# A change to a kernel

A Trainium2 kernel in raw Bass. Each change is traced through the code before it is run; then its result is given, and at the end why.

## The inputs

From the reference program:

~~~python
kernel_name = 'mk_decoder_postln_d4_seqx_r8_6c4b97'
~~~

The reference program's inputs, by name, type and shape:

~~~text
x: float32 [128, 64, 128]
ctx_1024: float32 [128, 64, 128]
itok_Bx1xSx1_0_63: int32 [128, 1, 64, 1]
mask_BxS2_ik0: int32 [128, 64]
L0_attn_wq: float32 [128, 128]
L0_attn_wk: float32 [128, 128]
L0_attn_wv: float32 [128, 128]
L0_attn_wo: float32 [128, 128]
L0_xattn_q_norm_w: float32 [8]
L0_xattn_k_norm_w: float32 [8]
L0_xattn_proj_w: float32 [128, 128]
L0_xattn_proj_b: float32 [128]
L0_ffn_router_weight: float32 [128, 8]
L0_ffn_w1: float32 [8, 128, 352]
L0_ffn_w2: float32 [8, 176, 128]
L1_attn_Wq: float32 [1024, 128]
L1_attn_Wk: float32 [256, 128]
L1_attn_Wv: float32 [256, 128]
L1_attn_Wo: float32 [128, 1024]
L1_xattn_Wq: float32 [128, 128]
L1_xattn_bq: float32 [128]
L1_xattn_Wk: float32 [128, 128]
L1_xattn_bk: float32 [128]
L1_xattn_Wv: float32 [128, 128]
L1_xattn_bv: float32 [128]
L1_xattn_Wo: float32 [128, 128]
L1_xattn_bo: float32 [128]
L1_ffn_in_proj_w: float32 [384, 128]
L1_ffn_in_proj_b: float32 [384]
L1_ffn_out_proj_w: float32 [128, 128]
L1_ffn_out_proj_b: float32 [128]
L1_ffn_ln1_g: float32 [128]
L1_ffn_ln1_b: float32 [128]
L1_ffn_ln2_g: float32 [128]
L1_ffn_ln2_b: float32 [128]
L1_ffn_w_group: float32 [128, 4]
L1_ffn_b_group: float32 [4]
L1_ffn_w_expert: float32 [4, 128, 2]
L1_ffn_b_expert: float32 [4, 2]
L1_ffn_w1: float32 [8, 128, 256]
L1_ffn_b1: float32 [8, 256]
L1_ffn_w2: float32 [8, 256, 128]
L1_ffn_b2: float32 [8, 128]
L2_attn_Wq: float32 [128, 128]
L2_attn_bq: float32 [128]
L2_attn_Wk: float32 [128, 128]
L2_attn_bk: float32 [128]
L2_attn_Wv: float32 [128, 128]
L2_attn_bv: float32 [128]
L2_attn_Wo: float32 [128, 128]
L2_attn_bo: float32 [128]
L2_xattn_Wq: float32 [128, 128]
L2_xattn_bq: float32 [128]
L2_xattn_Wk: float32 [128, 128]
L2_xattn_bk: float32 [128]
L2_xattn_Wv: float32 [128, 128]
L2_xattn_bv: float32 [128]
L2_xattn_Wo: float32 [128, 128]
L2_xattn_bo: float32 [128]
L2_ffn_ln_scale: float32 [128]
L2_ffn_ln_bias: float32 [128]
L2_ffn_attn_w: float32 [128, 128]
L2_ffn_attn_b: float32 [128]
L2_ffn_gate_w: float32 [8, 128]
L2_ffn_w1: float32 [8, 128, 512]
L2_ffn_b1: float32 [8, 512]
L2_ffn_w2: float32 [8, 512, 128]
L2_ffn_b2: float32 [8, 128]
L2_ffn_next_w: float32 [128, 128]
L2_ffn_next_b: float32 [128]
L3_attn_norm1_w: float32 [128]
L3_attn_Wx: float32 [128, 128]
L3_attn_Wy: float32 [128, 128]
L3_attn_conv_w: float32 [4, 128]
L3_attn_conv_b: float32 [128]
L3_attn_Wi: float32 [128, 128]
L3_attn_Wa: float32 [128, 128]
L3_attn_lam: float32 [128]
L3_attn_Wo: float32 [128, 128]
L3_attn_norm2_w: float32 [128]
L3_attn_Wg: float32 [128, 512]
L3_attn_Wu: float32 [128, 512]
L3_attn_Wd: float32 [512, 128]
L3_xattn_ln_q_w: float32 [128]
L3_xattn_ln_q_b: float32 [128]
L3_xattn_w_q: float32 [128, 128]
L3_xattn_b_q: float32 [128]
L3_xattn_ln_k_w: float32 [128]
L3_xattn_ln_k_b: float32 [128]
L3_xattn_w_k: float32 [128, 128]
L3_xattn_b_k: float32 [128]
L3_xattn_ln_v_w: float32 [128]
L3_xattn_ln_v_b: float32 [128]
L3_xattn_w_v: float32 [128, 128]
L3_xattn_b_v: float32 [128]
L3_xattn_ln_o_w: float32 [128]
L3_xattn_ln_o_b: float32 [128]
L3_xattn_w_o: float32 [128, 128]
L3_xattn_b_o: float32 [128]
L3_ffn_W_r: float32 [128, 128]
L3_ffn_W_k: float32 [128, 128]
L3_ffn_W_v: float32 [128, 128]
L3_ffn_mu_r: float32 [128]
L3_ffn_mu_k: float32 [128]
~~~

## The kernel

This version passes the check below. Parts that the changes do not touch are left out, as marked.

~~~python
from contextlib import ExitStack
import numpy as np
import concourse.bass as bass
from concourse import mybir
NB, SEQ, D = 128, 64, 128
HEADS, HD = 16, 8
P = 128
TOK = NB * SEQ
TILES = TOK // P
PAIRS = TILES // 2
BATCH = 512
NBATCH = TOK // BATCH
KVH, GD = 4, 64
HP, HQ = HEADS // 2, HEADS // 4
# ... lines 15 to 32 left out
class Signal:
    def __init__(self, ctx, nc, name):
        self.sem, self.base = ctx.enter_context(nc.semaphore(name)), 0
# ... lines 36 to 38 left out
        self.ctx, self.nc = ctx, nc
# ... lines 40 to 42 left out
    def advance(self, given, when=True):
        for name, n in given.items():
            if when:
                self[name].base += n
def after(count):
    return not isinstance(count, int) or count > 0
def pace(eng, S):
    eng.sem_inc(S["paced"].sem, 1)
class Memory(ExitStack):
# ... lines 52 to 54 left out
    def sb(self, name, shape, dt=F32):
        return self.enter_context(self.nc.sbuf_tensor(f"{self.layer}_{name}", shape, dt))
    def pb(self, name, shape, dt=F32):
        return self.enter_context(self.nc.psum_tensor(f"{self.layer}_{name}", shape, dt))
# ... lines 59 to 61 left out
        self.ok = i is not None or 0 <= c < n
        self.t = c if i is None else i * 4 + c
        self.par = c % 2
# ... lines 65 to 90 left out
def build(nc, io, out):
    ctx = ExitStack()
    with ctx:
        S = Signals(ctx, nc)
        def sb(name, shape, dt=F32):
            return ctx.enter_context(nc.sbuf_tensor(name, shape, dt))
        def pb(name, shape, dt=F32):
            return ctx.enter_context(nc.psum_tensor(name, shape, dt))
        X = sb("X", [P, TILES, D])
# ... lines 100 to 118 left out
        KB = sb("KB", [P, 2, HQ, 4, SEQ])
# ... lines 120 to 155 left out
        S.advance(dict(zeroed=1))
        def attention(L, q, k, v, o, qs=None, ks=None, gq=None, gqs=None, gk=None, gks=None, bq=None, bqs=None, bk=None, bks=None, bo=None,
# ... lines 158 to 160 left out
            CS = mem.sb("CS", [P, 2, 2, D])
            XR = mem.sb("XR", [P, 2, 2, D])
# ... lines 163 to 169 left out
            QK = mem.sb("QK", [P, 2, 2, 2 * P])
            KT, QT = QK[:, :, 0, :], QK[:, :, 1, :]
            VS = mem.sb("VS", [P, 2, 4, D]) if tables is not None else None
            PR = mem.sb("PR", [P, 2, HEADS, SEQ])
            PT = mem.sb("PT", [P, 2, HP, P])
            mx = mem.sb("mx", [P, 2, HEADS])
            rden = mem.sb("rden", [P, 2, HP, 2])
            ON = mem.sb("ON", [P, 2, D])
            OT = mem.sb("OT", [P, 2, P])
            RB = mem.sb("RB", [P, 2, 2, D])
# ... lines 180 to 185 stand in the diff
            OL = mem.sb("OL", [P, 2, D])
            SQ, Q4, Q2, Q1, MS = (mem.sb(n, [P, 2, HEADS * 2 * w]) for n, w in (("SQ", 8), ("Q4", 4), ("Q2", 2), ("Q1", 1), ("MS", 1))) if tally else [None] * 5
            MC = mem.sb("MC", [P, 2, HEADS * 2]) if tally else None
            psS = mem.pb("psS", [P, 4, 2 * HQ, SEQ])
            psP = mem.pb("psP", [P, 2, 4, P])
            psF = mem.pb("psF", [P, 512])
            psB = mem.pb("psB", [P, 512])
            psO, psOT, psJ = psB[:, 0:HP * VW], psP[:, 0, 0, :], psP[:, 1, 0, :]
            psSH = psS[:, :, 0:HQ, :]
            scale = HD ** -0.5
            MORE = (TILES - FIRST_X) // MORE_X
            e = 1 if ln_o else 0
            late = 1 if ks is None and not keymask else 0
            by_rows = tables is not None
            turn_c = cross and norm is not None and not by_rows
            raw = cross and norm != "ln" and not by_rows
            zero = zeros[:, 0:1]
            heads4 = lambda ap: ap.rearrange("p (r b) k -> p r b k", r=4)
            def made(eng, name, n):
                if after(n):
                    eng.wait_ge(S[name].sem, S[name].base + n)
            src = (CR if norm is None else CT) if cross else XT
            srcv = (CR if raw else CT) if cross else XT
            bias_row = rowx[:, 0, :] if ln_o else bo
            def parity_wait(eng, name, K, each):
                if K.i is None and K.c < 0:
                    return
                n = K.c // 4 if K.i is None else K.i + K.c // 4
                eng.wait_ge(S[f"{name}{K.u}"].sem, S[f"{name}{K.u}"].base + (n + 1) * each)
            def parity_sem(name, K):
                return S[f"{name}{K.u}"].sem
            def xrow(t):
                return X[:, t, :] if isinstance(t, int) else X[:, bass.ds(t, 1), :].rearrange("p a d -> p (a d)")
# ... lines 219 to 221 left out
            drain = 6 + e + late + (1 if affine is not None else 0) + (3 if tally else 0)
            with nc.Block() as block:
                @block.sync
                def _(sp):
                    def slot(T):
                        more = (T.c + 5) // 2
                        if arrive and T.i is None and T.par == 1 and 0 <= more < MORE:
                            tiles = slice(FIRST_X + more * MORE_X, FIRST_X + (more + 1) * MORE_X)
                            sp.dma_start(X[:, tiles, :], x_rows[:, tiles, :]).then_inc(S["rows_rest"].sem, 16)
# ... lines 231 to 241 stand in the diff
                            else:
# ... lines 243 to 248 stand in the diff
                            sp.dma_start(MI[:, N.u, :], io["mask"][bass.ds(N.p * 256, 256)].partition_broadcast(P)).then_inc(parity_sem("mask_in", N), 16)
                        if by_rows and N.ok:
                            made(sp, "o_v", N.p - 1)
                            for a in range(2):
                                pace(sp, S)
                                sp.dma_start(VS[64 * a:64 * a + 64, N.u, :, :], io["ctx"][bass.ds(N.p * 256, 256), :].rearrange("(s k) d -> k s d", s=4)).then_inc(parity_sem("ctx_in", N), 16)
                        if raw and N.ok:
                            made(sp, "f_v", N.p - 1)
                            pace(sp, S)
                            sp.dma_start(CR[:, N.u, :], io["ctxT"][:, bass.ds(N.p * 256, 256)]).then_inc(parity_sem("ctx_in", N), 16)
                    long_pipeline(sp, slot, drain, 12 if tally else 8)
                    if arrive:
                        sp.dma_start(W[:, FIRST_W:, :], io["W"][:, FIRST_W:, :]).then_inc(S["weights_rest"].sem, 16)
                        sp.dma_start(row[:, :, :], io["row"].partition_broadcast(P)).then_inc(S["weights_rest"].sem, 16)
                        sp.dma_start(angles[:, :, :], io["angles"]).then_inc(S["weights_rest"].sem, 16)
                        sp.wait_ge(S["weights_rest"].sem, S["weights_rest"].base + 48)
                @block.gpsimd
                def _(g):
                    def normalise(N, dst, src_, st, between, done):
# ... lines 268 to 270 left out
                        else:
                            nc.gpsimd.tensor_tensor(dst, src_, st[:, bass.ds(N.t, 2), 0:1].to_broadcast([P, 2, D]), ALU.subtract).then_inc(between.sem, 1)
                            g.wait_ge(between.sem, between.base + N.p + 1)
                            nc.gpsimd.tensor_tensor(dst, dst, st[:, bass.ds(N.t, 2), 1:2].to_broadcast([P, 2, D]), ALU.mult).then_inc(done.sem, 1)
                    def rope_rows(N):
                        pair = lambda ap: ap.rearrange("p (t d) -> p t d", t=2)
                        table = lambda n: tables[:, n, :].unsqueeze(1).to_broadcast([P, 2, D])
                        both = (CS[:, N.u], X[:, bass.ds(N.t, 2), :])
                        parity_wait(g, "rows_in", N, 16)
                        made(g, "ctx_normed", N.p)
                        made(g, "xs", N.p)
                        pace(g, S)
                        for n, rows in ((1, both[1]), (0, both[0])):
                            nc.gpsimd.tensor_tensor(pair(RA[:, n, 0]), rows, table(2 - 2 * n), ALU.mult).then_inc(S["rope_parts"].sem, 1)
                            for k in range(2):
                                m = nc.gpsimd.tensor_tensor(pair(RA[:, n, 1])[:, :, k:D:2], rows[:, :, 1 - k:D:2], table(3 - 2 * n)[:, :, k:D:2], ALU.mult)
                            m.then_inc(S["rope_parts"].sem, 1)
                        for n in (1, 0):
                            made(g, "rope_parts", 4 * N.p + 4 - 2 * n)
                            nc.gpsimd.tensor_tensor(RA[:, n, 0], RA[:, n, 0], RA[:, n, 1], ALU.add).then_inc(S["rope_sums"].sem, 1)
                        made(g, "f_k", N.p - 1)
                        for n, dst, st, done in ((1, XS, stat, "xs"), (0, CN, stat2, "ctx_normed")):
                            made(g, "rope_sums", 2 * N.p + 2 - n)
                            pace(g, S)
# ... lines 295 to 300 stand in the diff
                        nc.gpsimd.tensor_tensor(SQ[:, n, :].rearrange("p (t d) -> p t d", t=2), src_, src_, ALU.mult).then_inc(S[tally_].sem, 1)
                        for k, (a, b) in enumerate(((SQ, Q4), (Q4, Q2), (Q2, Q1))):
                            made(g, tally_, 4 * p + k + 1)
                            pair = a[:, n, :].rearrange("p (g h w) -> p g h w", g=2 * HEADS, h=2)
                            nc.gpsimd.tensor_tensor(b[:, n, :].rearrange("p (g w) -> p g w", g=2 * HEADS), pair[:, :, 0, :], pair[:, :, 1, :], ALU.add).then_inc(S[tally_].sem, 1)
                        made(g, tally_, 4 * p + 4)
                        made(g, read, p - 1)
                        pace(g, S)
                        nc.gpsimd.tensor_scalar(dst, Q1[:, n, :], 1.0 / HD, RMS_EPS, ALU.mult, ALU.add).then_inc(S[done].sem, 1)
                    def slot(T):
# ... lines 311 to 317 left out
                        F = T - 6 - e - late
                        U = F - 1
                        if U.par == 1 and U.ok and affine is not None:
                            rows = X[:, bass.ds(U.p * 2, 2), :]
                            made(g, "out_rows", U.p + 1)
                            pace(g, S)
                            nc.gpsimd.tensor_tensor(rows, rows, affine[0].unsqueeze(1).to_broadcast([P, 2, D]), ALU.mult).then_inc(S["scaled"].sem, 1)
                            made(g, "scaled", U.p + 1)
                            pace(g, S)
                            nc.gpsimd.tensor_tensor(rows, rows, affine[1].unsqueeze(1).to_broadcast([P, 2, D]), ALU.add)
                        if F.par == 1 and F.ok:
                            made(g, "stats", F.t + 1)
                            made(g, "out_rows", F.p - 1)
                            nc.gpsimd.tensor_tensor(rs[:, F.u, 0, :], mv[:, F.u, :, 1], eps[:, 0:2], ALU.add).then_inc(S["var_eps"].sem, 1)
                            made(g, "var_eps", F.p + 1)
                            nc.gpsimd.tensor_tensor(rs[:, F.u, 1, :], rs[:, F.u, 0, :], half[:, 0:2], ALU.pow).then_inc(S["rstd"].sem, 1)
                        N = T + 2
                        if T.par == 0 and N.ok and ks is not None:
                            made(g, "o_k", N.p + 1)
                            parity_wait(g, "keys_in", N - 4, 16 * HQ)
                            nc.gpsimd.tensor_tensor(KT[:, N.u], RA[:, 0, 0], RA[:, 0, 1], ALU.add).then_inc(S["k_roped"].sem, 1)
                        K = T + 1
                        if T.par == 1 and K.ok and qs is not None:
# ... lines 341 to 346 stand in the diff
                        if T.par == 0 and N.ok and by_rows:
                            rope_rows(N)
                        if T.par == 0 and N.ok and not by_rows:
                            if turn_c:
                                parity_wait(g, "rows_in", N, 16)
                                made(g, "f_tc", N.p - 1)
                                normalise(N, CN[:, N.u], CS[:, N.u], stat2, S["ctx_centred"], S["ctx_normed"])
                            made(g, "f_tx", N.p - 1)
                            xin = X[:, bass.ds(N.t, 2), :]
                            if norm == "ln":
                                nc.gpsimd.tensor_tensor(XS[:, N.u], xin, stat[:, bass.ds(N.t, 2), 1:2].to_broadcast([P, 2, D]), ALU.mult).then_inc(S["xs"].sem, 1)
                            elif norm:
                                normalise(N, XS[:, N.u], xin, stat, None, S["xs"])
                            else:
# ... lines 361 to 370 stand in the diff
                            mean_squares(Z.p, CS[:, Z.u], 0, MC[:, Z.u, :], "stat_root", "means")
                        if tally and T.par == 1 and Y.ok:
                            made(g, "out_rows", Y.p + 1)
                            mean_squares(Y.p, X[:, bass.ds(Y.p * 2, 2), :], 1, MS[:, Y.u, :], "stat2_root", "means2")
                    long_pipeline(g, slot, drain, 12 if tally else 8)
                @block.tensor
                def _(pe):
                    def fill_tx(M):
                        made(pe, "xs", M.p + 1)
                        made(pe, "o_tc" if turn_c else "o_q", M.p + 1 if turn_c else M.p)
# ... lines 381 to 383 left out
                    def fill_tc(M):
                        made(pe, "ctx_normed", M.p + 1)
# ... lines 386 to 389 left out
                    def fill_rows(N):
# ... lines 391 to 396 left out
                        m.then_inc(S["f_k"].sem, 1)
# ... lines 398 to 412 left out
                    def scores(T):
                        made(pe, "q_roped" if qs is not None else "o_k" if by_rows else "o_q", T.p + 1)
                        parity_wait(pe, "keys_in", T, 16 * HQ)
# ... lines 416 to 434 left out
                        m.then_inc(S["scores"].sem, 1)
# ... lines 436 to 446 left out
                    def slot(T):
# ... lines 448 to 457 left out
                        K = T + 1
# ... lines 459 to 503 left out
                    long_pipeline(pe, slot, drain, 12 if tally else 8)
                @block.scalar
                def _(act):
# ... lines 507 to 510 left out
                    def slot(T):
# ... lines 512 to 517 left out
                        if T.par == 0 and N.ok and by_rows:
                            made(act, "f_k", N.p + 1)
                            made(act, "scores", 2 * N.p - 2)
                            parity_wait(act, "keys_in", N - 4, 16 * HQ)
                            nc.scalar.activation(QK[:, N.u].rearrange("p c t -> p (c t)"), psF[:, :], ACT.Copy).then_inc(S["o_k"].sem, 1)
                        if T.par == 0 and N.ok and ks is None and not keymask and not by_rows:
                            made(act, "f_k", N.p + 1)
                            parity_wait(act, "keys_in", N - 4, 16 * HQ)
                            nc.scalar.activation(KT[:, N.u, :], psF[:, 0:256], ACT.Identity, bias=bk if bk is not None else zero).then_inc(S["o_k"].sem, 1)
                        K = T + 1
                        if T.par == 1 and K.ok and qs is None and not by_rows:
                            made(act, "f_q", K.p + 1)
                            made(act, "scores", 2 * K.p - 2)
                            nc.scalar.activation(QT[:, K.u, :], psF[:, 0:256], ACT.Identity, bias=bq if bq is not None else zero).then_inc(S["o_q"].sem, 1)
# ... lines 532 to 537 left out
                        if T.par == 0 and T.ok:
# ... lines 539 to 543 left out
                            for a in range(2):
                                if by_rows:
# ... lines 546 to 549 left out
                            m.then_inc(S["o_v"].sem, 1)
                        M = T + 3
                        if T.par == 1 and M.ok and not by_rows:
                            if turn_c:
                                made(act, "f_tc", M.p + 1)
                                made(act, "f_k" if raw else "f_v", M.p - 1)
                                nc.scalar.activation(CT[:, M.u, :], psF[:, 0:256], ACT.Copy).then_inc(S["o_tc"].sem, 1)
                            else:
                                rows_of_x(M)
                        if T.ok:
                            made(act, "shifted", T.t + 1)
# ... lines 561 to 566 stand in the diff
                    def rope_parts(N, filled, done, parts, tab, n, roped):
                        made(dv, filled, N.p + 1)
                        made(dv, roped, N.p)
                        by_seq = lambda ap: ap.rearrange("p (s k) -> p s k", s=4)
                        for j, (vec, op) in enumerate(parts):
                            table = rope[:, tab + j, :].unsqueeze(1).to_broadcast([P, 4, SEQ])
                            m = nc.vector.scalar_tensor_tensor(by_seq(RA[:, n, j]), by_seq(psF[:, 256 * j:256 * j + 256]), vec, table, op, ALU.mult)
                        m.then_inc(S[done].sem, 1)
                    def part(g_, b_):
                        return (g_, ALU.mult) if g_ is not None else (b_ if b_ is not None else zero, ALU.add)
                    def maximum(T):
                        if T.ok:
                            made(dv, "scores", T.t + 1)
                            nc.vector.tensor_reduce(heads4(mx[:, T.par, :].unsqueeze(2))[:, :, :, 0], psSH, AX, ALU.max).then_inc(S["maxed"].sem, 1)
                    def inputs(T):
                        N, K = T + 2, T + 1
                        if T.par == 0 and N.ok:
                            if ks is not None:
                                rope_parts(N, "f_k", "o_k", (part(gk, bk), part(gks, bks)), ck, 0, "k_roped")
                            elif keymask:
                                made(dv, "f_k", N.p + 1)
                                made(dv, "mask_used", N.p + 1)
                                parity_wait(dv, "keys_in", N - 4, 16 * HQ)
                                nc.vector.scalar_tensor_tensor(KT[:, N.u, :], psF[:, 0:256], bk, MF[:, N.u, :], ALU.add, ALU.mult).then_inc(S["o_k"].sem, 1)
                        if T.par == 1 and K.ok and qs is not None:
                            rope_parts(K, "f_q", "o_q", (part(gq, bq), part(gqs, bqs)), cq, 1, "q_roped")
                    def shift(T):
                        if T.ok:
                            made(dv, "maxed", T.t + 1)
                            made(dv, "turned_b", T.t - 1)
                            nc.vector.tensor_tensor(heads4(PR[:, T.par]), psSH, heads4(mx[:, T.par, :].unsqueeze(2)).to_broadcast([P, 4, HQ, SEQ]), ALU.subtract).then_inc(S["shifted"].sem, 1)
                    def small(T):
# ... lines 599 to 603 left out
                        if H.ok:
                            made(dv, "bn", H.t + 1)
                            pace(nc.vector, S)
                            nc.vector.bn_aggr(mv[:, H.u, H.par, :], st6[:, H.par, :]).then_inc(S["stats"].sem, 1)
                        if A.ok:
                            made(dv, "recip", A.t + 1)
                            made(dv, "o_ready" if ln_o else "o_turned", A.t - 1)
                            nc.vector.tensor_tensor(ON[:, A.par, :].rearrange("p (b h d) -> p b h d", h=2, d=HD),
                                                    o3[:, :, 0:2 * HD].rearrange("p b (h d) -> p b h d", h=2),
                                                    rden[:, A.par].unsqueeze(3).to_broadcast([P, HP, 2, HD]), ALU.mult).then_inc(S["normed"].sem, 1)
                        if J.ok:
# ... lines 615 to 618 left out
                            res = XR[:, J.u, J.par, :] if bias_row is not None else xrow(J.t)
                            nc.vector.tensor_tensor(RB[:, J.u, J.par, :], psJ, res, ALU.add).then_inc(S["res"].sem, 1)
# ... lines 621 to 623 left out
                        if J.ok:
                            made(dv, "res", J.t + 1)
                            made(dv, "stats", J.t - 1)
                            nc.vector.bn_stats(st6[:, J.par, :], RB[:, J.u, J.par, :]).then_inc(S["bn"].sem, 1)
# ... lines 628 to 631 left out
                        if ln_o and B.ok:
                            made(dv, "o_rstd", B.t + 1)
                            made(dv, "o_turned", B.t - 1)
                            nc.vector.tensor_scalar(OL[:, B.par, :], ON[:, B.par, :], mvo[:, B.par, 0:1], rso[:, B.par, 1:2], ALU.subtract, ALU.mult).then_inc(S["o_ready"].sem, 1)
                        if ln_o and A.ok:
                            made(dv, "o_bn", A.t + 1)
                            pace(nc.vector, S)
                            nc.vector.bn_aggr(mvo[:, A.par, :], st6o[:, A.par, :]).then_inc(S["o_stats"].sem, 1)
                    def slot(T):
                        if late:
                            small(T)
                            maximum(T)
                        else:
                            maximum(T)
                            inputs(T)
                        shift(T)
                        if not late:
                            small(T)
# ... lines 650 to 659 stand in the diff
                                pace(dv, S)
                                nc.vector.reciprocal(st[:, bass.ds(V_.p * 2, 2), :].rearrange("p t h -> p (t h)"), mean[:, V_.u, :]).then_inc(S[rooted].sem, 1)
                        M = T + 3
                        if T.par == 1 and M.ok and keymask:
# ... lines 664 to 670 stand in the diff
                                     "recip", "ot", "o_turned", "proj", "res", "bn", "stats"), TILES))
            S.advance(dict(keys_in0=8 * HQ * PAIRS, keys_in1=8 * HQ * PAIRS))
            S.advance(dict.fromkeys(("q_roped",), PAIRS), qs is not None)
            S.advance(dict.fromkeys(("k_roped",), PAIRS), ks is not None)
            S.advance(dict.fromkeys(("xres",), PAIRS), bias_row is not None)
            S.advance(dict(mask_used=PAIRS, mask_in0=8 * PAIRS, mask_in1=8 * PAIRS), keymask)
            S.advance(dict(ctx_in0=8 * PAIRS, ctx_in1=8 * PAIRS), raw)
            S.advance(dict(rows_in0=8 * PAIRS, rows_in1=8 * PAIRS, ctx_normed=PAIRS, f_tc=PAIRS, o_tc=PAIRS), turn_c)
            S.advance(dict(scaled=PAIRS), affine is not None)
            S.advance(dict(rows_rest=16 * MORE, weights_rest=48), arrive)
            S.advance(dict(ctx_centred=PAIRS), norm == "ln" and cross)
            S.advance(dict(rows_in0=8 * PAIRS, rows_in1=8 * PAIRS, squares=4 * PAIRS, squares2=4 * PAIRS, means=PAIRS, means2=PAIRS, stat_root=PAIRS, stat2_root=PAIRS), tally)
            S.advance(dict.fromkeys(("o_sum", "o_bn", "o_stats", "o_eps", "o_rstd", "o_ready"), TILES), ln_o)
            mem.close()
        def store():
            with nc.Block() as block:
                @block.sync
                def _(sp):
                    sp.dma_start(out.rearrange("(t p) d -> p t d", p=P), X[:, :, :]).then_inc(S["stored"].sem, 16)
# ... lines 690 to 721 left out
        def routed_experts(L, top, weights, router, bias=None, XO=None, later=None):
# ... lines 723 to 775 left out
            nb = mem.sb("nb", [P, 2, TB])
# ... lines 777 to 789 left out
            def made(eng, name, n):
                if n > 0:
                    eng.wait_ge(S[name].sem, S[name].base + n)
# ... lines 793 to 799 left out
            with nc.Block() as block:
                @block.sync
                def _(sp):
                    n = 3 if gated else 4
                    sp.dma_start(RW[:, :], io[router]).then_inc(S["router_in"].sem, 16)
                    sp.dma_start(TAB[:, :], io[f"rtab{top}"].partition_broadcast(P)).then_inc(S["router_in"].sem, 16)
                    sp.dma_start(TRI32[:, :], io["tri"]).then_inc(S["router_in"].sem, 16)
                    if not gated:
                        sp.dma_start(RBI[:, :], io[bias].partition_broadcast(P)).then_inc(S["router_in"].sem, 16)
# ... lines 809 to 825 left out
                    def expert(J):
# ... lines 827 to 829 left out
                        sp.dma_start(WB[:, J % 4, :], io[weights][bass.ds(which, P), :]).then_inc(S[WEIGHTS_IN[J % 4]].sem, 16)
                    def side_rows(b):
# ... lines 832 to 836 left out
                        sp.dma_start(CH[:, b % 2, :, :], io["ctx"][b * BATCH:(b + 1) * BATCH, :].rearrange("(t p) d -> p t d", p=P)).then_inc(S[name].sem, 16)
# ... lines 838 to 853 left out
                def _(g):
                    for p in parts:
                        for t in range(part_tile[p], part_tile[p + 1]):
                            if t % GT == 0:
                                made(g, "scanned", t // GT + 1)
                            for k in range(top):
                                nc.gpsimd.indirect_dma_start(out=sorted_x[p][:, :], out_offset=bass.IndirectOffsetOnAxis(ap=IDX[:, k, t:t + 1], axis=0),
                                                             in_=X[:, t, :], in_offset=None).then_inc(S[f"scattered{p}"].sem, 16)
                            if (t + 1) % TB == 0:
                                made(g, f"scattered{p}", 16 * top * (t + 1 - part_tile[p]))
                    def root(b):
                        made(g, "stats", b + 1)
                        made(g, "out_rows", b - 1)
                        nc.gpsimd.tensor_tensor(rt[:, 0, b % 2, 0, :], ag[:, 0, b % 2, :, 1], eps[:, 0:TB], ALU.add).then_inc(S["var_eps"].sem, 1)
                        made(g, "var_eps", b + 1)
                        nc.gpsimd.tensor_tensor(rt[:, 0, b % 2, 1, :], rt[:, 0, b % 2, 0, :], half[:, 0:TB], ALU.pow).then_inc(S["rstd"].sem, 1)
                    for p in parts:
# ... lines 871 to 876 left out
                        for b in range(lo, hi):
                            made(g, "mix", b - 3)
                            for t in range(b * TB, (b + 1) * TB):
                                for k in range(top):
                                    nc.gpsimd.indirect_dma_start(out=YG[:, b % 4, k, t % TB, :], out_offset=None, in_=sorted_y[p][:, :],
                                                                 in_offset=bass.IndirectOffsetOnAxis(ap=IDY[:, k, t:t + 1], axis=0)).then_inc(S[GATHERED[b % 4]].sem, 16)
# ... lines 883 to 959 left out
                def _(act):
# ... lines 961 to 981 left out
                    def root(n, b):
                        made(act, ("stats", "in_stats")[n], b + 1)
                        made(act, ("xn", "normed")[n], b - 1)
                        nc.scalar.activation(rt[:, n, b % 2, 0, :], ag[:, n, b % 2, :, 1], ACT.Sqrt, bias=eps[:, 0:1]).then_inc(S[("in_rstd", "rstd")[n]].sem, 1)
                    def tail(b):
                        C_ = b - (1 if gated else 2)
                        if C_ >= 0:
# ... lines 989 to 992 left out
                            m.then_inc(S["out_rows"].sem, 1)
# ... lines 994 to 999 left out
                    for J in range(BLOCKS):
                        if J + 1 < BLOCKS:
                            rows(J + 1)
                        for c in range(2):
# ... lines 1004 to 1008 left out
                            else:
                                made(act, "expert", J - 1)
                                nc.scalar.activation(G[:, J % 2, c, :], psH[:, c, :], ACT.Relu, bias=WB[:, J % 4, 512 + c:513 + c]).then_inc(S["g_ready"].sem, 1)
# ... lines 1012 to 1020 left out
                def _(dv):
# ... lines 1022 to 1029 left out
                    def choose_pair(g_):
# ... lines 1031 to 1034 left out
                        nc.vector.tensor_tensor(ex, lg, over(MG[:, 0, :], 8), ALU.subtract).then_inc(S["maxed"].sem, 1)
# ... lines 1036 to 1182 left out
                    def tail_pair(b):
                        A, B_ = b, b - 1
                        if 0 <= B_ < HERE:
                            made(dv, "rstd", B_ + 1)
                            made(dv, "out_rows", B_ - 1)
                            nc.vector.scalar_tensor_tensor(nb[:, B_ % 2, :], ag[:, 0, B_ % 2, :, 0], -1.0, rt[:, 0, B_ % 2, 1, :], ALU.mult, ALU.mult).then_inc(S["normed"].sem, 1)
# ... lines 1189 to 1199 left out
                    def tail_one(b):
# ... lines 1201 to 1214 left out
                        if C_ >= 0:
                            made(dv, "h_rstd", C_ + 1)
                            nc.vector.scalar_tensor_tensor(nb[:, C_ % 2, :], ag[:, 1, C_ % 2, :, 0], -1.0, rt[:, 1, C_ % 2, 1, :], ALU.mult, ALU.mult).then_inc(S["normed"].sem, 1)
# ... lines 1218 to 1273 left out
        class LateRows:
# ... lines 1275 to 1289 left out
            def made(self, eng, name, n):
                if n > 0:
                    eng.wait_ge(S[name].sem, S[name].base + n)
            def fetch(self, g, T):
# ... lines 1294 to 1301 left out
                for k in range(2):
                    nc.gpsimd.indirect_dma_start(out=self.YG[:, j % 4, k, :], out_offset=None, in_=self.sorted_y[t >= self.edge][:, :],
                                                 in_offset=bass.IndirectOffsetOnAxis(ap=self.IDY[:, k, t:t + 1], axis=0)).then_inc(S[f"gathered{j % 4}"].sem, 16)
# ... lines 1305 to 1313 left out
            def mix(self, dv, T):
                j, a, b = self.tile(T, 0), self.tile(T, 1), self.tile(T, 3)
                if j is not None:
# ... lines 1317 to 1319 left out
                    nc.vector.scalar_tensor_tensor(self.ACC[:, j % 4, :], self.YG[:, j % 4, 0, :], self.gate[:, 0, t:t + 1], X[:, t, :], ALU.mult, ALU.add).then_inc(S["own"].sem, 1)
# ... lines 1321 to 1327 left out
                if b is not None:
                    self.made(dv, "in_rstd", b + 1)
                    self.made(dv, "late_rows", b - 3)
                    nc.vector.scalar_tensor_tensor(self.nb[:, b % 4:b % 4 + 1], self.ag[:, b % 4, 0:1], -1.0, self.rt[:, b % 4, 1:2], ALU.mult, ALU.mult).then_inc(S["late_shift"].sem, 1)
# ... lines 1332 to 1334 left out
            def rows(self, act, T):
# ... lines 1336 to 1339 left out
                nc.scalar.activation(X[:, TILES - LATER + j, :], self.ACC[:, j % 4, :], ACT.Identity, scale=self.rt[:, j % 4, 1:2], bias=self.nb[:, j % 4:j % 4 + 1]).then_inc(S["late_rows"].sem, 1)
# ... lines 1341 to 1352 left out
        def row_root(B, ag, rt):
            nc.gpsimd.wait_ge(S["stats"].sem, S["stats"].base + B.b + 1)
            nc.gpsimd.tensor_tensor(rt[:, B.u, 0, :], ag[:, B.u, :, 1], eps[:, 0:TB], ALU.add).then_inc(S["var_eps"].sem, 1)
            nc.gpsimd.wait_ge(S["var_eps"].sem, S["var_eps"].base + B.b + 1)
            nc.gpsimd.tensor_tensor(rt[:, B.u, 1, :], rt[:, B.u, 0, :], half[:, 0:TB], ALU.pow).then_inc(S["rstd"].sem, 1)
        def row_out(B, src, ag, rt):
            nc.vector.wait_ge(S["rstd"].sem, S["rstd"].base + B.b + 1)
# ... lines 1360 to 1362 left out
            m.then_inc(S["out_rows"].sem, 1)
# ... lines 1364 to 1392 left out
        def expert_blocks():
# ... lines 1394 to 1401 left out
            RB = mem.sb("RB", [P, 2, TB, D])
# ... lines 1403 to 1408 left out
            def made(eng, name, n):
                if after(n):
                    eng.wait_ge(S[name].sem, S[name].base + n)
            def mask_in(B):
                return S["side_in1"] if B.u else S["side_in0"]
            with nc.Block() as block:
                @block.sync
                def _(sp):
                    def slot(B):
                        if B.c == -1 and B.i is None:
                            sp.dma_start(B2[:, :], io["b2c"]).then_inc(S["weights_in"].sem, 16)
                            sp.dma_start(cellq[:, :], io["cellT"]).then_inc(S["weights_in"].sem, 16)
                        if B.ok:
                            made(sp, "expert", B.b - 1)
                            got = (S["w_in0"] if B.u == 0 else S["w_in1"]).sem
                            sp.dma_start(B1[:, B.u, :], io["b1c"][bass.ds(B.e * P, P), :]).then_inc(got, 16)
                            sp.dma_start(W1[:, B.u, :], io["w1c"][bass.ds(B.e * D, D), :]).then_inc(got, 16)
                            sp.dma_start(W2[:, B.u, :, :], io["w2c"][bass.ds(B.e * FC * D, FC * D), :].rearrange("(c p) d -> p c d", p=P)).then_inc(got, 16)
# ... lines 1427 to 1433 left out
                def _(g):
                    def slot(B):
                        N, E = B + 1, B - 2
                        if N.ok:
                            made(g, "turned", N.b - 1)
                            nc.gpsimd.tensor_copy(XS[:, N.u], X[:, N.rows, :]).then_inc(S["xs"].sem, 1)
# ... lines 1440 to 1490 left out
                def _(act):
                    def slot(B):
                        A = B - 1
                        if B.ok:
                            made(act, "turned", B.b + 1)
                            made(act, "attn", B.b - 1)
                            nc.scalar.activation(XNT[:, B.u, :], psN[:, :], ACT.Identity, scale=C("L2g"), bias=C("L2b")).then_inc(S["xnt_out"].sem, 1)
                        if A.ok:
                            made(act, "next", A.b + 1)
                            made(act, "back", A.b - 1)
                            nc.scalar.activation(F[:, A.u, :], psF[:, :], ACT.Gelu, bias=C("L2fnb")).then_inc(S["next_out"].sem, 1)
                        if B.ok:
                            made(act, "expert", B.b - 1)
                            for c in range(FC):
                                made(act, "hidden", FC * B.b + c + 1)
                                nc.scalar.activation(H[:, B.u, c, :], psH[:, c % 2, :], ACT.Gelu, bias=B1[:, B.u, c:c + 1]).then_inc(S["gelu"].sem, 1)
                    deep_micros(act, slot)
                @block.vector
                def _(dv):
                    def slot(B):
# ... lines 1511 to 1525 left out
                        if A.ok:
# ... lines 1527 to 1530 left out
                            nc.vector.tensor_scalar(EO[:, A.u, :], psE[:, :], B2[:, bass.ds(A.e, 1)], None, ALU.add).then_inc(S["expert_out"].sem, 1)
# ... lines 1532 to 1536 left out
                        if E.ok:
                            made(dv, "back", E.b + 1)
                            made(dv, "out_rows", E.b - 1)
                            nc.vector.tensor_tensor(RB[:, E.u], psB[:, :].rearrange("p (t d) -> p t d", d=D), X[:, E.rows, :], ALU.add).then_inc(S["res"].sem, 1)
# ... lines 1541 to 1552 left out
                        if A.ok:
                            dv.wait_ge(mask_in(A).sem, mask_in(A).base + 32 * (A.e + 1))
                            made(dv, "side_made", A.b)
                            nc.vector.tensor_tensor(KEEP[:, :, :], MK[:, A.u, :, :], cellq[:, A.rows].unsqueeze(2).to_broadcast([P, TB, SEQ]), ALU.not_equal).then_inc(S["mask_keep"].sem, 1)
                            made(dv, "mask_keep", A.b + 1)
                            nc.vector.scalar_tensor_tensor(maskk[:, A.rows, :], KEEP[:, :, :], NEG, causal[:, :].unsqueeze(1).to_broadcast([P, TB, SEQ]), ALU.mult, ALU.add).then_inc(S["side_made"].sem, 1)
# ... lines 1559 to 1563 left out
        def channel_mix():
# ... lines 1565 to 1571 left out
            RG, RB = mem.sb("RG", [P, 2, TB, D]), mem.sb("RB", [P, 2, TB, D])
# ... lines 1573 to 1576 left out
            def made(eng, name, n):
                if after(n):
                    eng.wait_ge(S[name].sem, S[name].base + n)
# ... lines 1580 to 1597 left out
                            nc.gpsimd.tensor_copy(XS[:, M.u], X[:, M.rows, :]).then_inc(S["xs"].sem, 1)
# ... lines 1599 to 1603 left out
                            nc.gpsimd.tensor_tensor(RB[:, A.u], RB[:, A.u], X[:, A.rows, :], ALU.add).then_inc(S["res"].sem, 1)
# ... lines 1605 to 1671 left out
        def recurrent_block():
# ... lines 1673 to 1684 left out
            YB, XC, RG, IG = (mem.sb(n, [P, 2, BATCH]) for n in ("YB", "XC", "RG", "IG"))
# ... lines 1686 to 1691 left out
            RB = mem.sb("RB", [P, 2, TB, D])
# ... lines 1693 to 1699 left out
            def made(eng, name, n):
                if after(n):
                    eng.wait_ge(S[name].sem, S[name].base + n)
# ... lines 1703 to 1922 left out
                            nc.vector.tensor_tensor(RB[:, E.u], rows4(psK[:, :]), H1[:, E.u], ALU.add).then_inc(S["res"].sem, 1)
# ... lines 1924 to 1985 left out
        def grouped_attention(later):
# ... lines 1987 to 1991 left out
            QT = mem.sb("QT", [P, 2, QC, 2 * P])
            KT = mem.sb("KT", [P, 2, 2, 2 * P])
# ... lines 1994 to 1997 left out
            RB, st, ag, rs = mem.sb("RB", [P, 2, D]), mem.sb("st", [P, 2, 6]), mem.sb("ag", [P, 2, 2]), mem.sb("rs", [P, 2, 2])
# ... lines 1999 to 2002 left out
            scale = GD ** -0.5
# ... lines 2004 to 2027 left out
                        eng.wait_ge(S["scores"].sem, S["scores"].base + 2 * N.p - 2)
# ... lines 2029 to 2031 left out
                        eng.wait_ge(S["scores"].sem, S["scores"].base + 2 * N.p - 2)
# ... lines 2033 to 2056 left out
                            nc.gpsimd.tensor_copy(XS[:, N.u], X[:, bass.ds(N.t, 2), :]).then_inc(S["xs"].sem, 1)
# ... lines 2058 to 2060 left out
                                g.wait_ge(S["out_rows"].sem, S["out_rows"].base + A.t - 1)
                            nc.gpsimd.tensor_tensor(rs[:, A.par, 0:1], ag[:, A.par, 1:2], eps[:, 0:1], ALU.add).then_inc(S["var_eps"].sem, 1)
                            g.wait_ge(S["var_eps"].sem, S["var_eps"].base + A.t + 1)
                            nc.gpsimd.tensor_tensor(rs[:, A.par, 1:2], rs[:, A.par, 0:1], half[:, 0:1], ALU.pow).then_inc(S["rstd"].sem, 1)
# ... lines 2065 to 2074 left out
                            pe.wait_ge(S["xs"].sem, S["xs"].base + N.p + 1)
# ... lines 2076 to 2112 left out
                            m.then_inc(S["scores"].sem, 1)
# ... lines 2114 to 2128 left out
                                pe.wait_ge(S["res"].sem, S["res"].base + A.t)
# ... lines 2130 to 2178 left out
                            dv.wait_ge(S["scores"].sem, S["scores"].base + T.t + 1)
# ... lines 2180 to 2203 left out
                            dv.wait_ge(S["rstd"].sem, S["rstd"].base + E.t + 1)
                            nc.vector.tensor_scalar(X[:, bass.ds(E.t, 1), :].rearrange("p a d -> p (a d)"), RB[:, E.par, :],
                                                    ag[:, E.par, 0:1], rs[:, E.par, 1:2], ALU.subtract, ALU.mult).then_inc(S["out_rows"].sem, 1)
# ... lines 2207 to 2209 left out
                                dv.wait_ge(S["out_rows"].sem, S["out_rows"].base + A.t - 1)
                            nc.vector.tensor_tensor(RB[:, A.par, :], psJ, X[:, bass.ds(A.t, 1), :].rearrange("p a d -> p (a d)"), ALU.add).then_inc(S["res"].sem, 1)
                            dv.wait_ge(S["res"].sem, S["res"].base + A.t + 1)
# ... lines 2213 to 2278 left out
def kernel(**inputs):
# ... lines 2280 to 2282 left out
    T = lambda n: a[n].T
# ... lines 2284 to 2352 left out
    io = {n: nc.dram_tensor("in_" + n, v.shape, mybir.dt.from_np(v.dtype), kind="ExternalInput").ap() for n, v in arrays.items()}
    out = nc.dram_tensor("out", (TOK, D), F32, kind="ExternalOutput").ap()
    build(nc, io, out)
    res = run_bass_kernel_spmd(nc, [{"in_" + n: v for n, v in arrays.items()}], core_ids=[0])
    return res.results[0]["out"].reshape(NB, SEQ, D)
~~~

## The check

Each version is built for the chip and then run in the instruction-level simulator with its race detector on. The run must end, and the outputs must be finite and agree with the reference within bounds. A version can fail by a data race, a semaphore race, a deadlock, NaN or inf, wrong values, a read of memory that it has not written, or a refusal by the build. The simulator fills memory that was never written with NaN and refuses most reads of bytes that still belong to an earlier tile.

## Change 1, to the kernel above

~~~diff
--- before.py
+++ after.py
@@ -180,6 +180,7 @@
             st6 = mem.sb("st6", [P, 2, 6])
             mv = mem.sb("mv", [P, 2, 2, 2])
             rs = mem.sb("rs", [P, 2, 2, 2])
+            nb = mem.sb("nb", [P, 2, 2])
             st6o = mem.sb("st6o", [P, 2, 6])
             mvo = mem.sb("mvo", [P, 2, 2])
             rso = mem.sb("rso", [P, 2, 2])
@@ -231,11 +232,6 @@
                         if T.par == 1:
                             return
                         K, N, R_ = T + 2, T + 4, T + 6
-                        if K.ok:
-                            made(sp, "k_roped" if ks is not None else "o_k", K.p + 1)
-                            made(sp, "scores", 2 * K.p - 2)
-                            for b in range(HQ):
-                                sp.dma_start(KB[b:P:HQ, K.u, b, :, :].rearrange("p s k -> p (s k)"), KT[b:P:HQ, K.u, :]).then_inc(parity_sem("keys_in", K), 16)
                         if (turn_c or tally or by_rows) and R_.ok:
                             if by_rows:
                                 made(sp, "rope_parts", 4 * R_.p - 6)
@@ -243,6 +239,11 @@
                                 made(sp, "means" if tally else "ctx_normed", R_.p - 1)
                             pace(sp, S)
                             sp.dma_start(CS[:, R_.u, :, :], io["ctx"][bass.ds(R_.p * 256, 256), :].rearrange("(t p) d -> p t d", p=P)).then_inc(parity_sem("rows_in", R_), 16)
+                        if K.ok:
+                            made(sp, "k_roped" if ks is not None else "o_k", K.p + 1)
+                            made(sp, "scores", 2 * K.p - 2)
+                            for b in range(HQ):
+                                sp.dma_start(KB[b:P:HQ, K.u, b, :, :].rearrange("p s k -> p (s k)"), KT[b:P:HQ, K.u, :]).then_inc(parity_sem("keys_in", K), 16)
                         if keymask and N.ok:
                             made(sp, "mask_used", N.p - 1)
                             pace(sp, S)
@@ -295,6 +296,11 @@
                             r = st[:, bass.ds(N.t, 2), :].rearrange("p t (r b) -> p (t r) b", b=HQ).unsqueeze(3).to_broadcast([P, 8, HQ, HD])
                             nc.gpsimd.tensor_tensor(dst[:, N.u].rearrange("p t (r d b) -> p (t r) b d", r=4, b=HQ),
                                                     RA[:, n, 0].rearrange("p (g b d) -> p g b d", g=8, d=HD), r, ALU.mult).then_inc(S[done].sem, 1)
+                    def residual(T):
+                        A = T - 3 - late
+                        if A.par == 0 and A.ok and bias_row is not None:
+                            made(g, "res", 2 * (A.p - 1))
+                            nc.gpsimd.tensor_tensor(XR[:, A.u], X[:, bass.ds(A.t, 2), :], bias_row.unsqueeze(1).to_broadcast([P, 2, D]), ALU.add).then_inc(S["xres"].sem, 1)
                     def mean_squares(p, src_, n, dst, read, done):
                         tally_ = ("squares", "squares2")[n]
                         pace(g, S)
@@ -341,6 +347,8 @@
                             made(g, "o_q", K.p + 1)
                             made(g, "scores", 2 * K.p - 2)
                             nc.gpsimd.tensor_tensor(QT[:, K.u], RA[:, 1, 0], RA[:, 1, 1], ALU.add).then_inc(S["q_roped"].sem, 1)
+                        if by_rows:
+                            residual(T)
                         N = T + 4
                         if arrive and T.i is None and T.c == 7:
                             g.wait_ge(S["rows_rest"].sem, S["rows_rest"].base + 16 * MORE)
@@ -361,10 +369,8 @@
                                 nc.gpsimd.tensor_copy(XS[:, N.u], xin).then_inc(S["xs"].sem, 1)
                             if keep is not None:
                                 nc.gpsimd.tensor_tensor(keep[0][:, bass.ds(N.t, 2), :], xin, keep[1].unsqueeze(1).to_broadcast([P, 2, D]), ALU.add)
-                        A = T - 3 - late
-                        if A.par == 0 and A.ok and bias_row is not None:
-                            made(g, "res", 2 * (A.p - 1))
-                            nc.gpsimd.tensor_tensor(XR[:, A.u], X[:, bass.ds(A.t, 2), :], bias_row.unsqueeze(1).to_broadcast([P, 2, D]), ALU.add).then_inc(S["xres"].sem, 1)
+                        if not by_rows:
+                            residual(T)
                         Z, Y = T + 4, T - 9
                         if tally and T.par == 0 and Z.ok:
                             parity_wait(g, "rows_in", Z, 16)
@@ -561,6 +567,12 @@
                             nc.scalar.activation(PR[:, T.par], PR[:, T.par], ACT.Exp, scale=scale).then_inc(S["probs"].sem, 1)
                         if T.par == 1 and M.ok and turn_c:
                             rows_of_x(M)
+                        A = T - 6 - e - late
+                        if A.par == 1 and A.ok:
+                            made(act, "mean_out", A.p + 1)
+                            for a in range(2):
+                                m = nc.scalar.activation(xrow((A - 1 + a).t), RB[:, A.u, a, :], ACT.Identity, scale=rs[:, A.u, 1, a:a + 1], bias=nb[:, A.u, a:a + 1])
+                            m.then_inc(S["out_rows"].sem, 1)
                     long_pipeline(act, slot, drain, 12 if tally else 8)
                 @block.vector
                 def _(dv):
@@ -650,10 +662,8 @@
                         A = T - 6 - e - late
                         if A.par == 1 and A.ok:
                             made(dv, "rstd", A.p + 1)
-                            for a in range(2):
-                                xo = xrow((A - 1 + a).t)
-                                m = nc.vector.tensor_scalar(xo, RB[:, A.u, a, :], mv[:, A.u, a, 0:1], rs[:, A.u, 1, a:a + 1], ALU.subtract, ALU.mult)
-                            m.then_inc(S["out_rows"].sem, 1)
+                            made(dv, "out_rows", A.p - 1)
+                            nc.vector.scalar_tensor_tensor(nb[:, A.u, :], mv[:, A.u, :, 0], -1.0, rs[:, A.u, 1, :], ALU.mult, ALU.mult).then_inc(S["mean_out"].sem, 1)
                         for V_, par, mean, st, tallied, rooted in ((T + 3, 1, MC, stat2, "means", "stat_root"), (T - 10, 0, MS, stat, "means2", "stat2_root")):
                             if tally and T.par == par and V_.ok:
                                 made(dv, tallied, V_.p + 1)
@@ -664,7 +674,7 @@
                             parity_wait(dv, "mask_in", M, 16)
                             nc.vector.tensor_scalar(MF[:, M.u, :], MI[:, M.u, :], 0.0, None, ALU.not_equal).then_inc(S["mask_used"].sem, 1)
                     long_pipeline(dv, slot, drain, 12 if tally else 8)
-            S.advance(dict.fromkeys(("xs", "rstd", "var_eps", "out_rows", "f_k", "o_k", "o_v"), PAIRS))
+            S.advance(dict.fromkeys(("mean_out", "xs", "rstd", "var_eps", "out_rows", "f_k", "o_k", "o_v"), PAIRS))
             S.advance(dict.fromkeys(("f_tx", "f_q", "f_v", "o_tx", "o_q"), PAIRS), not by_rows)
             S.advance(dict(rope_parts=4 * PAIRS, rope_sums=2 * PAIRS, ctx_normed=PAIRS, rows_in0=8 * PAIRS, rows_in1=8 * PAIRS, ctx_in0=16 * PAIRS, ctx_in1=16 * PAIRS), by_rows)
             S.advance(dict.fromkeys(("scores", "shifted", "maxed", "probs", "pt_a", "pt_b", "turned_a", "turned_b", "pv", "normed",
~~~

### Trace

1. The diff, in order.
 - Attention gains `nb`, `[P, 2, 2]` fp32, 16 bytes per partition.
 - SP `slot`: the `K.ok` block (waits on `k_roped`/`o_k` and `scores`, then `HQ` DMAs into `KB`) moves below the `CS` load.
 - GpSimd: the `XR` sum becomes `residual(T)`. It is called before `N = T + 4` when `by_rows`, else in the old place.
 - ScalarE: writes the final rows to `X` from `RB`, `rs`, `nb`, after `mean_out`, and increments `out_rows`.
 - VectorE: the two `tensor_scalar` row writes become one `scalar_tensor_tensor` into `nb`, incrementing `mean_out`, after a wait on `out_rows`.
 - `S.advance` gains `mean_out`, `PAIRS`.

2. `nb`. The name carries the layer prefix through `mem.sb`, so the `nb` of `routed_experts` is another tensor. Its writer is VectorE (`nb[:, A.u, :]`, then `mean_out`) and its reader is ScalarE after `made(act, "mean_out", A.p + 1)`. Reuse: for pair p VectorE waits `out_rows >= p - 1`, so pair p-2, the former holder of slot `A.u`, has been read. Pair 0 gives -1 and pair 1 gives 0; neither count holds VectorE back. Pair 2 waits for 1, which is pair 0. The slot is covered.

3. Arithmetic of the row write. `nb = (mean * -1) * rstd`, and `Identity(scale * in + bias)` gives `rstd * RB - mean * rstd`, the same value as `(RB - mean) * rstd`. The operands are `[P, 1]` scale and bias in SBUF, which the Trainium skill allows for an ACTIVATE. `mean_out` rises by one per pair and is advanced by `PAIRS`, which agrees.

4. Can ScalarE and VectorE block each other? At slot T ScalarE waits for `mean_out` of pair A, made by VectorE in slot T after `rstd` of that pair. VectorE's own wait is for pair A-2. ScalarE's `Exp` of slot T is issued before its row write, so tile T's probabilities do not wait on it. VectorE's chain to `rstd` concerns tiles at least six slots older. No cycle shows in the printed lines.

5. Reuse of `rs`, `mv` and `RB` after moving the reader of `RB` and `rs` to ScalarE. For `rs`, GpSimd has `made(g, "out_rows", F.p - 1)`: pair 4 needs count 3, so pair 2's ScalarE reads are finished. `mv` is read by VectorE, and `mean_out` completes before `out_rows` does. `RB` is written by `nc.vector.tensor_tensor(RB[:, J.u, J.par, :], psJ, res, ALU.add)`; the waits in front of it (lines 615 to 618) are left out, so that reuse stays undecided.

6. `residual(T)` on GpSimd. With `by_rows` it now precedes `rope_rows`. Its wait `made(g, "res", 2 * (A.p - 1))` concerns tiles of pair A.p-2, far behind, and A = T-3-late. `XR[:, A.u]` is still released by that count. It reads `X` rows older than the ones `rope_rows` reads at T+4, and the row write for pair A comes later. Its wait is not on anything produced by this slot's `rope_rows`. It closes.

7. The moved SP block. The guard before the `CS` load, with `by_rows`, is `made(sp, "rope_parts", 4 * R_.p - 6)`, R_ = T+6. Which reads of `CS` does that count cover? The loads alternate over two slots by pair, so `CS[:, R_.u]` last held pair q = R_.p - 2.
 In `rope_rows` the loop is `for n, rows in ((1, both[1]), (0, both[0]))`, where `both[1]` is `X` and `both[0]` is `CS[:, N.u]`. Each trip increments `rope_parts` twice: once on the first product and once on the second of the two strided products. So pair q reaches 4q+2 after the `X` products and 4q+4 only after the `CS` products.

8. Numbers. T = 4: R_.p = 5, slot 1, former holder pair 3. The wait is 4*5-6 = 14. Pair 3 moves `rope_parts` from 12 to 16: 13 and 14 come from `X`, 15 and 16 from `CS`. At 14 no `CS` product of pair 3 has incremented. A middle trip, T = 20: R_.p = 13, wait 46, former holder pair 11, whose `CS` counts are 47 and 48. The same gap of two holds on every trip with a former holder, up to the last load.

9. What ordered these before? The removed-above lines: K = T+2, `made(sp, "o_k", K.p + 1)`. At T = 4, K.p = 3, the count is 4, so `o_k` of pair 3 had to be finished. ScalarE makes it after `made(act, "f_k", N.p + 1)`; the rows turned for that pair come from `CN` and `XS`, which `rope_rows` writes after `rope_sums`, itself after `rope_parts` 4q+4. Thus the old order put the `CS` products of pair 3 before the load on SP. In the new order this wait stands after the load.

10. Does another SP wait replace it? The preceding even slot, T = 2, waits `o_k` for K.p = 2, pair 2 only, and `scores` 2. Its `ctx_in` part waits `o_v` at N.p - 1 = 2, pairs 0 and 1. The `ks` alternative, `k_roped`, is not what `by_rows` produces, since ScalarE's `by_rows` branch increments `o_k`. `pace` only increments. Nothing on SP reaches pair 3's `CS` products.

11. The reader's side: GpSimd waits `rows_in` for the pair being read, not against the next load. In-order issue on GpSimd leaves the `CS` products of pair 3 still to run at count 14, and the load from SP is an independent DMA into the same bytes. The other branches (`ctx_normed` or `means` at R_.p - 1) cover pair R_.p - 2 for their waited products, so only `by_rows` opens the gap.

12. Weighing. New buffer, arithmetic and slot reuse close; `RB` reuse is undecided. The gap on `CS` is an unordered DMA write against GpSimd reads on each trip of a `by_rows` layer, which the race detector should report before any wrong value is compared. The forecast is a data race on `CS`. The remaining doubt is whether a `by_rows` layer is built here, since the calls are left out.

Verdict before the run: it fails with a data race (chance of passing: 8 in 100).

### Result

The version failed with a data race.

~~~text
RaceCondition: Single-core race (core 0)
WRITE(L0x_CS) without proper synchronization with prior op READ(L0x_CS) which is Pool instruction #490, but this WRITE is only synchronized with Pool instructions through #489. The current op is SDMA packets on HWDGE queue of SP (qSPDynamicHW) engines 0,1,2,3,4,5,6,7,8,9,10,11,12,13,14,15 (#178 on engine 0).
Prior Instruction I-4161 :  PL TensorTensor out=[dt.float32@L0x_RA_set:[[1024, 128], [1, 256]]] in=[dt.float32@L0x_CS_set:[[512, 128], [1, 256]], dt.float32@turn_rows_set+256:[[512, 128], [0, 2], [1, 128]]] op=AluOpType.mult  update:S[rope_parts]++1
Current Instruction I-3973 :  SP DMACopy out=[dt.float32@L0x_CS_set:[[512, 128], [128, 2], [1, 128]]] in=[dt.float32@in_ctx_set+65536:[[128, 128], [16384, 2], [1, 128]]] queue=qSPDynamicHW mode=Copy oob_is_err=True cce_op=AluOpType.bypass single_packet=False ant_dge_precooked=True  update:S[rows_in0]+=16
~~~

## Trying a fix

Steps 7 to 9 found this fault. The `CS` write takes `in_ctx` from element 65536, pair 2, whose guard asks `rope_parts` for 2; the unsynchronised Pool #490 is pair 0's first `CS` product, count 3. The guard must cover count 4, hence `4 * R_.p - 4`.

~~~diff
--- before.py
+++ after.py
@@ -235,5 +235,5 @@
                         if (turn_c or tally or by_rows) and R_.ok:
                             if by_rows:
-                                made(sp, "rope_parts", 4 * R_.p - 6)
+                                made(sp, "rope_parts", 4 * R_.p - 4)
                             else:
                                 made(sp, "means" if tally else "ctx_normed", R_.p - 1)
~~~

For former holder q = R_.p - 2 the wait becomes 4q+4, the increment of the last `CS` product, so the load follows all three reads. No cycle arises: GpSimd issues those products two slots earlier and they need only older loads. Pairs 0 and 1 still skip the wait. The risk left is `RB`, now read by ScalarE, whose reuse guard lies in lines 615 to 618; a wait on `out_rows` there is likely. Chance of passing: 85 in 100.

The patched version passed the check.

The run confirms that `4 * R_.p - 4` cures the fault; it was not run on a chip. The moved load and all else of change 1 stay; only the load's overlap with the old `CS` reads goes. The forecast's "need only older loads" is false: `rope_rows` also waits for `ctx_normed` and `xs` of the previous pair. Its `RB` guard in lines 615 to 618 is a guess that the pass does not prove.

## Why change 1 failed

The rule comes from the code: a load into `CS` must come after the last `CS` product of the slot's former pair, through a wait on its `rope_parts` count or on something made only after that count.

Before the change, the `K.ok` block stood above that load. For the reported load, at T = -2, its `made(sp, "o_k", K.p + 1)` covered the missing counts.

A chip is exposed as well. By the Trainium skill's DMA page, the DMA engines do not wait on semaphores: any semaphore wait happens on the issuing sequencer before dispatch, so new rows may land while Pool reads the old ones.

The trace in hindsight. Steps 7 to 10 decided it, and they hold. The hand trips at T = 4 and T = 20 recount correctly, and the report shows the same gap earlier, at T = -2.

Step 9 leaned on `fill_rows`, whose body is left out, for the link from `CN` and `XS` to `f_k`. The message's `L0x_CS` and `rope_parts` settle step 12's doubt that a `by_rows` layer is built. Step 12's "on each trip" is too wide: the loads of pairs 0 and 1 have no former pair, as step 8 allows. Step 5's open `RB` reuse stays in the patched version, which passed, so the simulator finds no fault there; the lines in front of that write are still unseen.

To carry over. When a block with waits is moved below a DMA load on the same queue, list what those waits had ordered for that load. Then check that the waits still in front of the load, its own guard among them, reach the last read of the slot's former pair, counting increments in the order the reader issues them.
